# A change to a kernel

A Trainium2 kernel in Tile. Each change is traced through the code before it is run; then its result is given, and at the end why.

## The inputs

From the reference program:

~~~python
kernel_name = 'mk_prb_d1_jaxref_r2_013e1a'
_drawn_inputs = setup_inputs
def setup_inputs(seed: int=0):
    np.random.seed(seed)
    _w = jnp.asarray
    def _L0_attn_setup():
        import jax, jax.numpy as jnp
        import numpy as np
        H = 2048
        D = H // 4
        key = jax.random.key(seed)
        k1, k2, k3, k4, k5 = jax.random.split(key, 5)
        x = jax.random.normal(k1, (4, 2048, H), dtype=jnp.float32)
        s_in = 1.0 / np.sqrt(H)
        Wqkv = jax.random.normal(k2, (H, 3 * D), dtype=jnp.float32) * s_in
        bqkv = jax.random.normal(k3, (3 * D,), dtype=jnp.float32) * 0.01
        Wo = jax.random.normal(k4, (D, H), dtype=jnp.float32) * (1.0 / np.sqrt(D))
        bo = jax.random.normal(k5, (H,), dtype=jnp.float32) * 0.01
        return {'x': x, 'Wqkv': Wqkv, 'bqkv': bqkv, 'Wo': Wo, 'bo': bo}
    _L0_attn_in = _L0_attn_setup()
    def _L0_ffn_setup():
        import jax, jax.numpy as jnp
        import numpy as np
        IN_F = 2048
        OUT_F = 2048
        RANK = 8
        NUM_EXPERTS = 64
        TOP_K = 16
        ROUTER_DIM = 16
        ALPHA = 32
        SCALING = ALPHA / TOP_K
        BOTTLENECK = NUM_EXPERTS * RANK
        key = jax.random.key(seed)
        ks = jax.random.split(key, 5)
        x = jax.random.normal(ks[0], (4, 2048, IN_F), dtype=jnp.float32)
        bound_a = float(np.sqrt(6.0 / IN_F))
        A_w = jax.random.uniform(ks[1], (BOTTLENECK, IN_F), jnp.float32, -bound_a, bound_a)
        B_w = jax.random.normal(ks[2], (OUT_F, BOTTLENECK), dtype=jnp.float32) * 0.02
        Wq_w = jax.random.normal(ks[3], (ROUTER_DIM, IN_F), dtype=jnp.float32) * 0.02
        keys = jax.random.normal(ks[4], (NUM_EXPERTS, ROUTER_DIM), dtype=jnp.float32) * 0.01
        return {'x': x, 'A_w': A_w, 'B_w': B_w, 'Wq_w': Wq_w, 'keys': keys}
    _L0_ffn_in = _L0_ffn_setup()
    _d = {'L0_attn_x': _L0_attn_in['x'], 'L0_attn_Wqkv': _L0_attn_in['Wqkv'], 'L0_attn_bqkv': _L0_attn_in['bqkv'], 'L0_attn_Wo': _L0_attn_in['Wo'], 'L0_attn_bo': _L0_attn_in['bo'], 'L0_ffn_A_w': _L0_ffn_in['A_w'], 'L0_ffn_B_w': _L0_ffn_in['B_w'], 'L0_ffn_Wq_w': _L0_ffn_in['Wq_w'], 'L0_ffn_keys': _L0_ffn_in['keys']}
    _x0 = _d['L0_attn_x']
    _d['L0_attn_x'] = jax.random.normal(jax.random.fold_in(jax.random.key(seed), 1), (2, 2048, 2048), dtype=_x0.dtype)
    del _x0
    return _d
def setup_inputs(seed=0):
    import zlib
    import numpy as np
    out = dict(_drawn_inputs(seed))
    spreads = {}
    factors = {'L0_attn_bqkv': 5.802, 'L0_attn_bo': 5.737}
    for name, (base, spread) in spreads.items():
        noise = np.random.default_rng([zlib.crc32(name.encode()), seed]).standard_normal(out[name].shape)
        drawn = base * np.exp(spread * noise) if base else spread * noise
        out[name] = jnp.asarray(drawn.astype(out[name].dtype))
    for name, factor in factors.items():
        out[name] = (out[name] * factor).astype(out[name].dtype)
    return out
~~~

## The kernel

This version passes the check below. Parts that the changes do not touch are left out, as marked.

~~~python
from contextlib import ExitStack
import concourse.bass as bass
import concourse.tile as tile
from concourse import mybir
from concourse.masks import make_identity
from concourse._compat import with_exitstack
F32 = mybir.dt.float32
FR = mybir.dt.float32r
AF = mybir.ActivationFunctionType
ALU = mybir.AluOpType
AX = mybir.AxisListType
PSUM = bass.MemoryType.PSUM
DRAM = bass.MemoryType.DRAM
P = 128
C = 2048
NCH = C // P
D = 512
ND = D // P
NE = 64
RANK = 8
RD = 16
TOPK = 16
T = 512
NT = T // P
VH = (D + RD) // 2
# ... lines 26 to 32 stand in the diff
    def __init__(self, pool, *tags):
        self.pool, self.tags, self.n = pool, tags, 0
    def __call__(self, shape, dtype, name):
        t = self.tags[self.n % len(self.tags)]
        self.n += 1
        n = 1
        for k in shape[1:]:
            n *= k
        whole = self.pool.tile([shape[0], n], dtype, name=name, tag=t, bufs=1)
        flat = whole[:, :n]
        if len(shape) == 2:
            return flat
        axes = [f"a{j}" for j in range(len(shape) - 1)]
        sizes = dict(zip(axes[1:], shape[2:]))
        return flat.rearrange(f"p ({' '.join(axes)}) -> p {' '.join(axes)}", **sizes)
PASSES = ((1, 0), (0, 1), (0, 0))
@with_exitstack
def attn_ffn_kernel(ctx: ExitStack, tc, x, xT, wq, wv, wob, bqk, bv, bo, keysT, out):
    nc = tc.nc
    NTOK = x.shape[0]
    SEQ = 2048
    NB = NTOK // T
    BPB = SEQ // T
    NK = SEQ // P
    KC = 2 * ND
    HC = NCH // 2
    NFP = 6
    dram = ctx.enter_context(tc.tile_pool(name="scratch", bufs=1, space=DRAM))
    const = ctx.enter_context(tc.tile_pool(name="const", bufs=1))
    sb = ctx.enter_context(tc.tile_pool(name="sb", bufs=1))
# ... lines 63 to 65 left out
    def wide(*js):
        return Ring(sb, *(f"G{j}" for j in js))
    def half(*js):
        return Ring(sb, *(f"H{j}" for j in js))
    def mid(*js):
        return Ring(sb, *(f"h{j}" for j in js))
    order = [(f"B{j}", 1024) for j in range(37)] + [(f"G{j}", 17 * 64) for j in range(10)]
    order += [(f"h{j}", 9 * 64) for j in range(4)] + [(f"H{j}", 512) for j in range(9)]
    for tag, words in order:
        sb.tile([P, words], F32, name=f"slot{tag}", tag=tag, bufs=1)
    def acc():
        return psum.tile([P, T], F32, name="acc", tag="acc", bufs=7)
    def misc(shape=None):
        return psum.tile(shape or [P, T], F32, name="misc", tag="misc", bufs=1)
# ... lines 80 to 84 left out
    def behind(*keys):
        ctx_ = ExitStack()
        for k in keys:
            ctx_.enter_context(tc.issue_after(last[k].ins))
        return ctx_
    def split_hi(hi, src):
        nc.scalar.copy(hi, src)
    def split_lo(lo, src, hi, eng=None):
        return (eng or nc.vector).tensor_tensor(lo, src, raw(hi), ALU.subtract)
    def product(ps, st, mv, first, end):
        for n, (a_, b_) in enumerate(PASSES):
            last["pe"] = nc.tensor.matmul(
                ps, st(a_), mv(b_), start=first and n == 0, stop=end and n == 2
# ... lines 98 to 100 left out
    q_d = [scratch(f"q_d{i}_", ND) for i in range(NB)]
    k_d = [scratch(f"k_d{i}_", ND) for i in range(NB)]
    v_d = [scratch(f"v_d{i}_", NT) for i in range(NB)]
    oz_d = [dram.tile([2, ND, P, T], F32, name=f"oz_d{i}") for i in range(NB)]
    sq_d = [[dram.tile([P, HC * P], F32, name=f"sq_d{k}_{fp}") for fp in range(NFP)] for k in range(4)]
    sv_d = [[dram.tile([P, HC // 2, VH], F32, name=f"sv_d{k}_{g}") for g in range(2)] for k in range(4)]
    tw_d = [[dram.tile([P, 2, 2, T], F32, name=f"tw_d{p}_{kk}") for kk in range(ND)] for p in range(2)]
# ... lines 108 to 115 left out
        pending.clear()
    r_xh = big(*range(22))
    r_xs = big(22, 23, 24)
# ... lines 119 to 125 stand in the diff
    r_gT = half(3)
# ... lines 127 to 138 stand in the diff
    def rstd(dst, var, n):
        ve = const.tile([P, NT], F32, name="ve", bufs=2)
        nc.vector.tensor_scalar(ve[:, :n], var, EPS, None, ALU.add)
        nc.gpsimd.tensor_tensor(dst, ve[:, :n], nhalf[:, :n], ALU.pow)
    def row_stats(mv, xs, parts, st):
        for xt in xs:
            for h in range(xt.shape[1] // 512):
                nc.vector.bn_stats(st[:, parts, :], xt[:, h * 512 : (h + 1) * 512])
                parts += 1
        if parts == 4:
# ... lines 149 to 156 stand in the diff
                xs = r([P, cols], F32, "xs")
                r0 = i * T + t * P
# ... lines 159 to 164 stand in the diff
            pt = misc([2 * NT, P])
            nc.tensor.transpose(pt, mr.rearrange("p a t -> p (a t)"), ident)
            ts = const.tile([2 * NT, P], F32, name="ts", bufs=1)
            nc.scalar.copy(ts, pt)
            sd = dram.tile([2 * NT, P], F32, name=f"sd{i}")
            nc.sync.dma_start(sd, ts)
            mb = r_mb([P, 2, T], F32, "mb")
            nc.sync.dma_start(
                mb.rearrange("p a t -> p (a t)"),
                sd.rearrange("a b -> (a b)").unsqueeze(0).to_broadcast([P, 2 * T]),
            )
            out[i] = mb
        return [lambda t=t: rows(t) for t in range(NT)] + [finish_]
    mbs = {}
    def norm(i, mb):
        xn = []
        for c in range(NCH):
            xc = r_xc([P, T], F32, "xc")
            nc.sync.dma_start(xc, xT[c * P : (c + 1) * P, i * T : (i + 1) * T])
            nc.vector.tensor_tensor(xc, xc, mb[:, 0, :], ALU.subtract)
            nc.vector.tensor_tensor(xc, xc, mb[:, 1, :], ALU.mult)
            xh = r_xh([P, 2, T], FR, "xh")
            split_hi(xh[:, 0, :], xc)
            split_lo(xh[:, 1, :], xc, xh[:, 0, :])
            xn.append(xh)
        return xn
    def weights(src, shape, eng=None):
        ws = r_ws([P, *shape], F32, "ws")
        last["sp"] = nc.sync.dma_start(ws, src)
        wh = r_wh([P, 2, *shape], FR, "wh")
        split_hi(wh[:, 0], ws)
        last["dve"] = split_lo(wh[:, 1], ws, wh[:, 0], eng)
        return wh
    def values_out(i, t, h, r, qr, ps, u=None):
# ... lines 199 to 215 stand in the diff
        return weights(wv[h, ch, :, cc : cc + 2, :], [2, VH], eng)
    def router_in():
# ... lines 218 to 224 stand in the diff
            for c2 in range(NCH // 2):
                wh = wv_piece(h, c2)
                for cc in range(2):
                    c = 2 * c2 + cc
                    for t in range(NT):
                        sl = slice(t * P, (t + 1) * P)
                        product(
# ... lines 232 to 237 stand in the diff
        return qr
    def first_block():
        xs0 = [r_xs, r_xs, r_xs] + [big(j) for j in range(16, 21)]
        xn = [r_xh([P, 2, T], FR, "xh") for c in range(NCH)]
        rows, mv = {}, const.tile([P, NT, 2], F32, name="mv", bufs=2)
        rs = const.tile([P, NT], F32, name="rs")
        def load(t, cols):
            rows[t] = [xs0[2 * t + c]([P, 1024], F32, "xs") for c in range(2)]
            for c in range(2):
                for h in range(1024 // cols):
                    a = h * cols
                    nc.sync.dma_start(
                        rows[t][c][:, a : a + cols],
                        x[t * P : (t + 1) * P, c * 1024 + a : c * 1024 + a + cols],
                    )
        def normal(t):
            st = const.tile([P, 4, 6], F32, name="st6", bufs=2)
            row_stats(mv[:, t, :], rows[t], 0, st)
            rstd(rs[:, t : t + 1], mv[:, t, 1:2], 1)
        def scale(t):
            for c in range(2):
                for h in range(2):
                    v = rows[t][c][:, h * 512 : (h + 1) * 512]
                    nc.vector.tensor_scalar(
                        v, v, mv[:, t, 0:1], rs[:, t : t + 1], ALU.subtract, ALU.mult
                    )
        def turn(t, g0=0, g1=NCH // 4):
            sl = slice(t * P, (t + 1) * P)
            for g in range(g0, g1):
# ... lines 267 to 271 left out
                for part in range(2):
                    for j in range(4):
                        hi, lo = (xn[4 * g + j][:, a, sl] for a in range(2))
# ... lines 275 to 279 left out
        def piece(c2, h, eng=None):
# ... lines 281 to 303 left out
        ps = [acc() for t in range(NT)]
# ... lines 305 to 312 left out
        for c2 in range(3):
# ... lines 314 to 317 left out
        for c2 in range(3, N2):
# ... lines 319 to 325 left out
        qr = router_in()
# ... lines 327 to 329 left out
        for c2 in range(N2):
# ... lines 331 to 334 left out
        for c2 in range(N2):
# ... lines 336 to 339 left out
        ps = [acc() for t in range(NT)]
        for c2 in range(N2):
# ... lines 342 to 353 left out
    def choose(qT):
# ... lines 355 to 361 left out
        wk = r_wk([P, NT, NE], F32, "wk")
# ... lines 363 to 381 left out
    def gates(i, wk):
        pg = misc([P, NT // 2, P])
        for u in range(NT // 2):
            nc.tensor.transpose(
                pg[:, u, :], wk[:, 2 * u : 2 * u + 2, :].rearrange("p t e -> p (t e)"), ident
            )
        gT = r_gT([P, NT // 2, P], F32, "gT")
        nc.scalar.copy(gT, pg)
        gd = dram.tile([NE, RANK, T], F32, name=f"gd{i}")
        for t in range(NT):
            g = gT[NE * (t % 2) : NE * (t % 2 + 1), t // 2, :]
            nc.sync.dma_start(
                gd[:, :, t * P : (t + 1) * P], g.unsqueeze(1).to_broadcast([NE, RANK, P])
            )
        return gd.rearrange("e r t -> (e r) t")
# ... lines 397 to 400 left out
    def feature_out(i, f, ps, gx, u=None):
# ... lines 402 to 424 left out
    def ftile(i, f, xn, gx, then=None):
        ps = acc()
        kind, dc = divmod(f, ND)
        fh, n = divmod(dc, 2)
        whole = []
        for ch in range(2):
            w = r_wu([P, HC, P], F32, "wu")
            last["sp"] = nc.sync.dma_start(w.rearrange("p k f -> p (k f)"), wq[fh, ch, 2 * kind + n])
            whole.append(w)
            for c4 in range(2):
                ws = w[:, 4 * c4 : 4 * c4 + 4, :]
                wh = r_wh([P, 2, 4, P], FR, "wh")
                split_hi(wh[:, 0], ws)
                last["dve"] = split_lo(wh[:, 1], ws, wh[:, 0])
                for cc in range(4):
                    c = ch * HC + 4 * c4 + cc
                    product(
                        ps, lambda a: wh[:, a, cc, :], lambda b: xn[c][:, b, :],
                        c == 0, c == NCH - 1,
                    )
        flush()
        feature_out(i, f, ps, gx)
        return whole
    def four_sums(w00, w01, w10, w11, dst):
        tt = nc.gpsimd.tensor_tensor
        tt(w11, w10, w11, ALU.add)
        tt(w10, w00, w10, ALU.subtract)
        tt(w00, w11, w00, ALU.subtract)
        tt(w01, w01, w00, ALU.subtract)
        with behind("store"):
            for k, w in enumerate((w11, w00, w10, w01)):
                nc.sync.dma_start(dst(k), w)
    def value_sums_in(m):
        w = {}
        for fh in range(2):
            for ch in range(2):
                w[fh, ch] = r_ws([P, 2, VH], F32, "ws")
                nc.sync.dma_start(w[fh, ch], wv[fh, ch, :, 2 * m : 2 * m + 2, :])
        return w
    def value_sums(m, w):
        four_sums(
            w[0, 0], w[0, 1], w[1, 0], w[1, 1],
            lambda k: sv_d[k][m // 2][:, 2 * (m % 2) : 2 * (m % 2) + 2, :],
        )
# ... lines 469 to 478 stand in the diff
    pieces = [
        (j, ph, it, g)
        for j in PAIRS for ph in PHASES for it in ITEMS[ph] for g in range(2 if it == "V" else 1)
    ]
    ready = {}
    def fetch(n):
        if n >= len(pieces):
            return
        j, ph, it, g = pieces[n]
        w = WHERE[ph]
        if it == "V":
            shape = [P, HC // 2, VH]
            src = sv_d[w][g] if isinstance(w, int) else wv[w][:, 4 * g : 4 * g + 4, :]
        else:
            shape = [P, HC * P]
            src = sq_d[w][it] if isinstance(w, int) else wq[w][it]
        ws = r_pw(shape, F32, "pw")
        last["sp"] = nc.sync.dma_start(ws, src)
        hi, lo = (r_ph(shape, FR, "pw") for a in range(2))
# ... lines 498 to 504 stand in the diff
        def load(cp):
            t = big(group[cp])([P, 2, T], F32, "xq")
            c0 = (ch * HC + 2 * cp) * P
            i = 2 * j + a
            nc.sync.dma_start(
                t, xT[c0 : c0 + 2 * P, i * T : (i + 1) * T].rearrange("(k p) t -> p k t", p=P)
            )
# ... lines 512 to 518 stand in the diff
            [lambda cp=cp: norm(cp) for cp in range(NCP)],
        )
    def split_steps(j, ph, ch, a):
        def one(cp):
            t = xg[j, ch, a, cp]
            hi, lo = (r_t([P, 2, T], FR, "t") for k in range(2))
            split_hi(hi, t)
            split_lo(lo, t, hi)
            tsp[j, ph, cp] = hi, lo
        return [lambda cp=cp: one(cp) for cp in range(NCP)]
    def sum_steps(j, eng, to, x0, x1, op):
        def one(cp):
            eng.tensor_tensor(xg[(j, *to, cp)], xg[(j, *x0, cp)], xg[(j, *x1, cp)], op)
        return [lambda cp=cp: one(cp) for cp in range(NCP)]
    def mixed(*lists):
        n = max(map(len, lists))
        return [
            st for k in range(n) for ls in lists
            for st in ls[k * len(ls) // n : (k + 1) * len(ls) // n]
        ]
# ... lines 539 to 575 stand in the diff
        i0, i1 = 2 * j, 2 * j + 1
        if it == "V":
            t_of = [(t, p[:, :VH]) for t, p in enumerate(ps)]
            X_, Y_ = XV, YV
            if ph == "P1":
                X_[j] = r_xv([P, NT, VH], F32, "xv")
            if ph == "P5":
                Y_[j] = [r_yv([P, 2, VH], F32, "yv") for k in range(2)]
            x_at = lambda t: X_[j][:, t, :]
            y_at = lambda t: Y_[j][t // 2][:, t % 2, :]
        else:
            t_of = [(it, ps)]
            if ph == "P1" and it % 2 == 0:
                XU[j, it // 2] = r_xu([P, 2, T], F32, "xu")
            if ph == "P5" and it % 2 == 0:
                g = GROUPS[0 if j % 2 else 3]
                YU[j, it // 2] = big(g[it // 2])([P, 2, T], F32, "yu")
            x_at = lambda f: XU[j, f // 2][:, f % 2, :]
            y_at = lambda f: YU[j, f // 2][:, f % 2, :]
        def result(i, h, n, p, u):
            if it == "V":
                values_out(i, n, h, r_vs, qr, p, u)
            else:
                feature_out(i, ND * (n // 2) + 2 * h + n % 2, p, gx, u)
        if it == "V" and ph in ("P2", "P3"):
            for n, p in t_of:
                u = x_at(n) if ph == "P2" else y_at(n)
                nc.vector.tensor_tensor(qr[:, n, :RD], p[:, :RD], u[:, :RD], ALU.add)
# ... lines 604 to 619 left out
    def phase(j, ph, n):
        steps = beside(j, ph)
        ops = [tsp[j, ph, cp] for cp in range(NCP)]
        qr, gx = None, {}
        i = 2 * j + (ph in ("P3", "P7"))
        for m, it in enumerate(ITEMS[ph]):
            ps = [acc() for t in range(NT)] if it == "V" else acc()
            for g in range(2 if it == "V" else 1):
                w = ready.pop(n)
                n += 1
                if it != "V":
# ... lines 631 to 635 left out
                else:
                    for cc in range(HC // 2):
                        c = g * HC // 2 + cc
                        for t in range(NT):
                            sl = slice(t * P, (t + 1) * P)
                            product(
                                ps[t][:, :VH], lambda a: ops[c // 2][a][:, c % 2, sl],
                                lambda b: w[b][:, cc, :], c == 0, c == HC - 1,
                            )
                fetch(n + 1)
            flush()
# ... lines 647 to 669 stand in the diff
            nc.sync.dma_start(raw(t), k_d[b * BPB + kb][dc])
            kt[b, kb, dc] = t
    def load_q(blk):
        for dc in range(ND):
            t = r_qt([P, 2, T], FR, "qt")
            nc.sync.dma_start(raw(t), q_d[blk][dc])
            qt[blk, dc] = t
    xn, qr = first_block()
# ... lines 678 to 684 stand in the diff
            pairs = [(1, True), (0, False), (3, True), (2, False), (5, True), (4, False)]
# ... lines 686 to 696 stand in the diff
                if k == 1:
                    qT = router(qr)
                if k == 2:
                    wk = choose(qT)
                if k == 4:
                    gf = gates(i, wk)
            if f >= 2 * ND:
                gx[f - 2 * ND] = gate(gf, f - 2 * ND)
            with behind("sp", "pe"):
                for st in todo.get(k, []):
                    st()
            if k == 3 * ND - 1 and i == 0:
# ... lines 709 to 720 stand in the diff
            if fh == 1 and vsum:
                value_sums(*vsum)
# ... lines 723 to 729 stand in the diff
    r_yv = mid(2, 3)
    r_vs = mid(0, 1)
    r_ev = big(27, 28, 29, 9)
# ... lines 733 to 738 stand in the diff
                sA, sB, sC, sD = GROUPS
                r_kt = big(*sC, *sB, *T_SLOTS[:8])
                r_qt = big(*sD, 6, 7, 8, 9)
            if j == PAIRS[-1] and ph == "P4":
# ... lines 743 to 746 left out
    s_slots = [*sA, *T_SLOTS[8:], 27, 28]
    r_sp = big(*s_slots)
    r_M = half(0, 1)
    r_mt = half(2)
    r_mq = half(3)
    r_mbc = half(4)
# ... lines 753 to 759 stand in the diff
    ones = mid(2)([P, P], F32, "ones")
    nc.vector.memset(ones, 1.0)
    onesr = const.tile([P, P], FR, name="onesr")
    nc.scalar.copy(onesr, ones)
    NQ = T // 32
    mr32 = const.tile([P, 32], F32, name="mr32")
    nc.vector.memset(mr32, 0.0)
    mrT = const.tile([P, 32], F32, name="mrT")
    mhl = const.tile([32 + NQ, 32], FR, name="mhl")
    nc.vector.memset(raw(mhl), 0.0)
    pick = const.tile([32 + NQ, NQ], F32, name="pick")
    nc.vector.tensor_tensor(
        pick, ident[: 32 + NQ, :NQ], ident[: 32 + NQ, 32 : 32 + NQ], ALU.add
    )
    def score(s):
        blk, k = divmod(s, NK)
        b = blk // BPB
        ps = acc()
        sl = slice((k % NT) * P, (k % NT + 1) * P)
        for dc in range(ND):
            product(
                ps, lambda a: kt[b, k // NT, dc][:, a, sl], lambda c: qt[blk, dc][:, c, :],
                dc == 0, dc == ND - 1,
            )
        if s % 2 == 0:
            S[s + 1] = r_sp([P, 2, T], F32, "sp")
            st = S[s + 1][:, 0, :]
# ... lines 787 to 789 left out
        S[s] = st
# ... lines 791 to 795 left out
    def maxes(blk):
# ... lines 797 to 815 left out
        M[blk] = mq
    def spread(blk):
        pm = misc()
        nc.tensor.matmul(
            pm, onesr[: 32 + NQ], M[blk].rearrange("p a i -> p (a i)"), start=True, stop=True
        )
        M[blk] = r_mbc([P, T], F32, "mbc")
        nc.scalar.copy(M[blk], pm)
    def soft(s):
        blk, k = divmod(s, NK)
        st = S[s]
        nc.vector.tensor_tensor(st, st, M[blk], ALU.subtract)
        nc.scalar.activation(st, st, AF.Exp, scale=SCALE)
        ph = r_ph([P, 2, T], FR, "ph")
        split_hi(ph[:, 0, :], st)
        split_lo(ph[:, 1, :], st, ph[:, 0, :])
        pt_[s] = ph
        if k == 1:
            L[blk] = r_L([P, T], F32, "L")
            nc.vector.tensor_tensor(L[blk], S[s - 1], st, ALU.add)
        elif k > 1:
            nc.vector.tensor_tensor(L[blk], L[blk], st, ALU.add)
    def weigh(s):
        blk, k = divmod(s, NK)
        b = blk // BPB
        if k == 0:
# ... lines 842 to 867 stand in the diff
    NH = T // TH
    NA = TH // P
    tw, S_, U, xo, bo_bc = {}, {}, {}, {}, {}
    X = {}
    def combos(p, kk):
        w0, w1, t12 = (r_tw([P, 2, T], F32, "tw") for a in range(3))
        nc.sync.dma_start(w0, wob[:, kk, 2 * p : 2 * p + 2, :])
        nc.sync.dma_start(w1, wob[:, ND + kk, 2 * p : 2 * p + 2, :])
        nc.gpsimd.tensor_tensor(t12[:, 0, :], w0[:, 1, :], w0[:, 0, :], ALU.subtract)
        nc.gpsimd.tensor_tensor(t12[:, 1, :], w1[:, 1, :], t12[:, 0, :], ALU.subtract)
        nc.gpsimd.tensor_tensor(w1[:, 1, :], w1[:, 1, :], w0[:, 1, :], ALU.subtract)
        nc.gpsimd.tensor_tensor(w1[:, 0, :], t12[:, 1, :], w1[:, 0, :], ALU.subtract)
# ... lines 880 to 899 stand in the diff
            t = r_x([P, ND, TH], F32, "xz")
            nc.sync.dma_start(
                t, oz_d[2 * j + a][b, :, :, h * TH : (h + 1) * TH].rearrange("k p t -> p k t")
            )
            X[g, a, b] = t
    def stationary(q, step):
        g = q % (NB // 2 * NH)
        x = {(a, b): X[g, a, b] for a in range(2) for b in range(2)}
        if step == "P2":
            X[g, "S1"] = r_x([P, ND, TH], F32, "xz")
            nc.vector.tensor_tensor(X[g, "S1"], x[1, 0], x[1, 1], ALU.add)
        if step == "P6":
            nc.vector.tensor_tensor(x[1, 0], x[0, 0], x[1, 0], ALU.subtract)
            nc.vector.tensor_tensor(x[0, 0], X[g, "S1"], x[0, 0], ALU.subtract)
        if step == "P3":
            nc.vector.tensor_tensor(x[0, 1], x[0, 1], x[0, 0], ALU.subtract)
        src = {
            "P1": x[0, 0], "P2": x[0, 1], "P6": x[0, 0], "P5": X.get((g, "S1")),
            "P3": x[0, 1], "P7": x[1, 0], "P4": x[1, 1],
        }[step]
        hi, lo = (r_s([P, ND, TH], FR, "s") for a in range(2))
        split_hi(hi, src)
        split_lo(lo, src, hi)
        S_[q, step] = (hi, lo)
    def load_bo(p):
        t = r_bo([P, 2, T], F32, "bo_bc")
# ... lines 926 to 942 left out
    def finish(q, t, a, c, ps, op=ALU.add):
# ... lines 944 to 946 left out
    def multiply(q, step, t, ps=None):
        p = q // (NB // 2 * NH)
        sl = slice(t * P, (t + 1) * P)
        more = ps is not None
        ps = ps if more else acc()
        for kk in range(ND):
            st, mv = S_[q, step], tw[p, step, kk]
# ... lines 954 to 960 left out
    def combine(q, step, t, ps):
# ... lines 962 to 970 left out
        elif step == "P6":
            nc.vector.tensor_tensor(u, u, ps, ALU.add)
        elif step == "P5":
            if t == 0:
                unit[1] = r_u([P, NA, T], F32, "u")
            v = unit[1][:, t, :]
            nc.vector.tensor_tensor(v, u, ps, ALU.add)
            for a in range(2):
                nc.gpsimd.tensor_tensor(xo[q, t, a, 1], xo[q, t, a, 1], v, ALU.add)
        elif step == "P3":
            finish(q, t, 0, 1, ps)
        elif step == "P7":
            nc.vector.tensor_tensor(u, u, ps, ALU.add)
            nc.gpsimd.tensor_tensor(xo[q, t, 1, 0], xo[q, t, 1, 0], u, ALU.add)
            finish(q, t, 1, 1, ps)
        elif step == "P4":
            finish(q, t, 1, 0, ps, ALU.subtract)
    NG = NB // 2 * NH
    unit = {}
    jobs = [(q, step) for q in range(2 * NG) for step in STEPS]
    def ahead(n):
        if n >= len(jobs):
            return
        q, step = jobs[n]
        if step == "P1":
            load_x(q % NG) if q < 2 * NG else None
        stationary(q, step)
# ... lines 998 to 1004 stand in the diff
            score(s)
            if k == 3 and blk + 1 < NB:
                load_q(blk + 1)
            if blk % BPB == BPB - 1 and k % NT == NT - 1 and blk + 1 < NB:
                load_k(blk // BPB + 1, k // NT)
# ... lines 1010 to 1052 stand in the diff
            residual(q, t, 0, 0)
        bank = {}
# ... lines 1055 to 1061 stand in the diff
            for t in range(NA):
                ps = multiply(q, step, t, bank.get(t) if step == "P2" else None)
                if step == "P1":
                    bank[t] = ps
                combine(q, step, t, ps)
            if n + 3 + 7 * q >= 3:
# ... lines 1068 to 1077 stand in the diff
    from concourse.bass_utils import run_bass_kernel_spmd
    x = np.ascontiguousarray(inputs["L0_attn_x"]).reshape(-1, C)
    ntok = x.shape[0]
    wqkv = np.asarray(inputs["L0_attn_Wqkv"])
    bqkv = np.asarray(inputs["L0_attn_bqkv"])
# ... lines 1083 to 1085 left out
    stat = np.concatenate([wqkv[:, : 2 * D], a_t], axis=1)
    stat = stat.reshape(2, NCH // 2, P, 3, 2, 2, P).transpose(4, 0, 3, 5, 2, 1, 6)
    stat = stat.reshape(2, 2, 6, P, NCH // 2 * P)
    vr = np.concatenate([wq_t, wqkv[:, 2 * D :]], axis=1)
    vr = vr.reshape(2, NCH // 2, P, 2, VH).transpose(3, 0, 2, 1, 4)
    ob = np.concatenate([np.asarray(inputs["L0_attn_Wo"]), b_t], axis=0)
    ob = ob.reshape(2, 2, 2, P, C // T, T).transpose(3, 1, 0, 2, 4, 5)[:, :, ::-1]
    ob = ob.reshape(P, 2 * ND, C // T, T)
    data = {
        "x": x,
        "xT": x.T,
        "wq": stat,
# ... lines 1098 to 1104 stand in the diff
    data = {f"in_{k}": np.ascontiguousarray(v) for k, v in data.items()}
    nc = bacc.Bacc("TRN2", target_bir_lowering=False, num_devices=1, dynamic_dma_scratch_size=1024)
    args = [nc.dram_tensor(k, v.shape, mybir.dt.from_np(v.dtype), kind="ExternalInput").ap() for k, v in data.items()]
# ... lines 1108 to 1111 left out
    return np.asarray(r.results[0]["out_y"]).reshape(np.asarray(inputs["L0_attn_x"]).shape)
~~~

## The check

Each version is built for the chip and then run in the instruction-level simulator with its race detector on. The run must end, and the outputs must be finite and agree with the reference within bounds. A version can fail by a data race, a semaphore race, a deadlock, NaN or inf, wrong values, a read of memory that it has not written, or a refusal by the build. The simulator fills memory that was never written with NaN and refuses most reads of bytes that still belong to an earlier tile. Tile gives a tile its slot at its first write; tiles of one tag take their slots in the order in which the code first writes them, while other ready work may be reordered; a deadlock over slots is found when the kernel is built. The race detector takes semaphore waits and drains, with what follows from them, as order. Queue order serves between TensorE's matmuls and transposes, except in the row-tile case below; on another engine it does not order a compute instruction's write after an earlier compute instruction's read, whatever the distance. It also counts as data races, when nothing orders them, two engines on one PSUM bank and 32-partition quadrant, reads included; two matmuls from different row tiles of one tiling mode into one bank and quadrant; and two Pool instructions in which different Q7 cores both read or both write the same 16 partitions, the cores being counted from each operand's start partition. A wait on an engine's compute instruction covers its earlier compute instructions. Most reads of SBUF or PSUM bytes last written under another tensor's name are refused, padding included.

## Change 1, to the kernel above

~~~diff
--- before.py
+++ after.py
@@ -26,7 +26,7 @@
 EPS = 1e-5
 SCALE = 1.0 / (512.0 ** 0.5)
 LOW = -3.0e38
-LAG = 19
+LAG = 20
 def raw(ap):
     return ap.bitcast(F32)
 class Ring:
@@ -119,7 +119,7 @@
     r_mb = big(25, 26)
     r_ev = big(27, 28, 29)
     r_xc = Ring(sb, "H7", "H8", "B30", "B31")
-    r_wu = Ring(sb, "B34", "B35", "B36", "G8", "G9", "B32", "B33")
+    r_wu = Ring(sb, "B34", "B35", "G8", "G9", "B36", "B32", "B33")
     r_wh = wide(0, 1, 2, 3, 4, 5, 6, 7)
     r_ws = mid(0, 1, 2, 3)
     r_g = half(0, 1, 2)
@@ -127,12 +127,12 @@
     r_qT = half(3)
     r_sc = half(4)
     r_wk = half(5)
-    bv_bc = half(6)([P, D], F32, "bv_bc")
+    bv_sb = const.tile([P, ND], F32, name="bv_sb")
     kblk = const.tile([P, NT, NE], F32, name="kblk")
     bqk_sb = const.tile([P, 2 * ND], F32, name="bqk_sb")
     def constants():
         nc.sync.dma_start(bqk_sb, bqk)
-        nc.sync.dma_start(bv_bc, bv.to_broadcast([P, D]))
+        nc.sync.dma_start(bv_sb, bv)
         nc.gpsimd.memset(kblk, 0.0)
         for t in range(NT):
             nc.sync.dma_start(kblk[32 * t : 32 * t + RD, t, :], keysT)
@@ -149,8 +149,11 @@
             nc.vector.bn_aggr(mv, st)
         return parts
     def stats_steps(i, r, cols, out):
-        mv = const.tile([P, NT, 2], F32, name="mv", bufs=2)
+        part = {}
         def rows(t):
+            if t == 0:
+                part["mv"] = const.tile([P, NT, 2], F32, name="mv", bufs=2)
+            mv = part["mv"]
             st = const.tile([P, 4, 6], F32, name="st6", bufs=2)
             parts = 0
             for c in range(C // cols):
@@ -159,6 +162,7 @@
                 nc.sync.dma_start(xs, x[r0 : r0 + P, c * cols : (c + 1) * cols])
                 parts = row_stats(mv[:, t, :], [xs], parts, st)
         def finish_():
+            mv = part["mv"]
             mr = const.tile([P, 2, NT], F32, name="mr", bufs=2)
             nc.vector.tensor_copy(mr[:, 0, :], mv[:, :, 0])
             rstd(mr[:, 1, :], mv[:, :, 1], NT)
@@ -199,17 +203,15 @@
         n0 = RD if h == 0 else 0
         at = 0 if h == 0 else VH - RD
         vs = r([P, 2, VH], FR, "vs")
-        v = raw(vs[:, 1, :])
-        b = bv_bc[:, at : at + VH - n0]
         if u is None:
-            nc.vector.tensor_tensor(v[:, n0:], ps[:, n0:VH], b, ALU.add)
+            v = ps
             if h == 0:
                 nc.scalar.copy(qr[:, t, :RD], ps[:, :RD])
         else:
+            v = raw(vs[:, 1, :])
             nc.vector.tensor_tensor(v[:, n0:], ps[:, n0:VH], u[:, n0:], ALU.add)
-            nc.gpsimd.tensor_tensor(v[:, n0:], v[:, n0:], b, ALU.add)
-        split_hi(vs[:, 0, n0:], v[:, n0:])
-        split_lo(vs[:, 1, n0:], v[:, n0:], vs[:, 0, n0:])
+        split_hi(vs[:, 0, n0:], v[:, n0:VH])
+        split_lo(vs[:, 1, n0:], v[:, n0:VH], vs[:, 0, n0:])
         store(v_d[i][t][:, :, at : at + VH - n0], raw(vs[:, :, n0:]))
     def wv_piece(h, c2, eng=None):
         ch, cc = divmod(2 * c2, HC)
@@ -218,7 +220,7 @@
         qr = const.tile([P, NT, 32], F32, name="qr", bufs=1)
         nc.gpsimd.memset(qr, 0.0)
         return qr
-    def values(i, xn):
+    def values(i, xn, steps):
         qr = router_in()
         for h in range(2):
             ps = [acc() for t in range(NT)]
@@ -232,6 +234,9 @@
                             ps[t][:, :VH], lambda a: xn[c][:, a, sl], lambda b: wh[:, b, cc, :],
                             c == 0, c == NCH - 1,
                         )
+                if steps and c2 % 3 == 1:
+                    with behind("sp", "pe"):
+                        steps.pop(0)()
             flush()
             for t in range(NT):
                 values_out(i, t, h, r_ev, qr, ps[t])
@@ -469,10 +474,10 @@
     PHASES = ("P1", "P2", "P6", "P5", "P3", "P7", "P4")
     WHERE = {"P1": (0, 0), "P2": (0, 1), "P4": (1, 1), "P5": 0, "P6": 1, "P7": 2, "P3": 3}
     GROUPS = ((10, 11, 12, 13), (16, 17, 18, 19), (20, 21, 0, 1), (2, 3, 4, 5))
-    T_SLOTS = (14, 15, 30, 31, 22, 23, 24, 34, 35, 36, 32, 33)
+    T_SLOTS = (14, 15, 30, 31, 22, 23, 24, 36, 34, 35, 32, 33)
     PAIRS = range(1, NB // 2)
     NCP = HC // 2
-    xg, tsp, gfs = {}, {}, {}
+    xg, tsp, gfs, stat_steps = {}, {}, {}, {}
     ITEMS = {
         ph: ["V", *range(NFP)] if ph in ("P2", "P3") else [*range(NFP), "V"] for ph in PHASES
     }
@@ -498,7 +503,7 @@
         split_hi(hi, ws)
         last["dve"] = split_lo(lo, ws, hi)
         ready[n] = hi, lo
-    def x_steps(j, ch, a, eng=None):
+    def x_steps(j, ch, a):
         n = 2 * ch + a
         at = {0: 0, 2: 1, 1: 2, 3: 3}[n]
         group = GROUPS[at if j % 2 else 3 - at]
@@ -512,7 +517,7 @@
             xg[j, ch, a, cp] = t
         def norm(cp):
             t, mb = xg[j, ch, a, cp], mbs[2 * j + a]
-            (eng or nc.gpsimd).tensor_tensor(t, t, mb[:, 0:1, :].to_broadcast([P, 2, T]), ALU.subtract)
+            nc.vector.tensor_tensor(t, t, mb[:, 0:1, :].to_broadcast([P, 2, T]), ALU.subtract)
             nc.vector.tensor_tensor(t, t, mb[:, 1:2, :].to_broadcast([P, 2, T]), ALU.mult)
         return (
             [lambda cp=cp: load(cp) for cp in range(NCP)],
@@ -539,37 +544,42 @@
     def beside(j, ph):
         b00, b01, b10, b11 = (0, 0), (0, 1), (1, 0), (1, 1)
         more = j + 1 in PAIRS
+        s0, s1 = stat_steps.get(2 * j + 2), stat_steps.get(2 * j + 3)
         if ph == "P1":
+            t3 = sum_steps(j, nc.vector, b01, b11, b01, ALU.subtract)
             if j > PAIRS[0]:
-                return mixed(split_steps(j, "P2", *b10), x_steps(j, *b11)[1])
-            q = [x_steps(j, *b, nc.vector) for b in (b10, b01, b11)]
+                return mixed(
+                    split_steps(j, "P2", *b10), x_steps(j, *b01)[1], x_steps(j, *b11)[1], t3
+                )
+            q = [x_steps(j, *b) for b in (b10, b01, b11)]
             loads = [st for k in range(3) for st in q[k][0]]
             return loads + mixed(q[0][1], split_steps(j, "P2", *b10)) + mixed(q[1][1], q[2][1])
         if ph == "P2":
+            t3 = sum_steps(j, nc.vector, b01, b11, b01, ALU.subtract) if j == PAIRS[0] else []
             return mixed(
-                sum_steps(j, nc.vector, b01, b11, b01, ALU.subtract),
-                sum_steps(j, nc.vector, b00, b01, b00, ALU.add), split_steps(j, "P6", *b00),
+                t3, sum_steps(j, nc.vector, b00, b01, b00, ALU.add), split_steps(j, "P6", *b00)
             )
         if ph == "P6":
             return mixed(
                 sum_steps(j, nc.vector, b10, b10, b00, ALU.subtract),
                 sum_steps(j, nc.vector, b00, b11, b00, ALU.subtract), split_steps(j, "P5", *b00),
-                stats_steps(2 * j + 2, r_xr, 512, mbs) if more else [],
+                s0[:NT] if more else [],
             )
         if ph == "P5":
-            return mixed(
-                split_steps(j, "P3", *b11),
-                stats_steps(2 * j + 3, r_xr, 512, mbs) if more else [],
-            )
+            steps = mixed(split_steps(j, "P3", *b11), s1[:NT] if more else [])
+            return steps[:2] + s0[NT:] + steps[2:] if more else steps
         if ph == "P3":
             n = x_steps(j + 1, *b00) if more else ([], [])
-            return n[0] + mixed(split_steps(j, "P7", *b01), n[1])
+            steps = mixed(split_steps(j, "P7", *b01), n[1][:2])
+            return n[0] + (s1[NT:] if more else []) + steps
         if ph == "P7":
             n = x_steps(j + 1, *b10) if more else ([], [])
-            return n[0] + mixed(split_steps(j, "P4", *b10), n[1])
+            return n[0] + mixed(split_steps(j, "P4", *b10), n[1][:2])
         if more:
-            n = x_steps(j + 1, *b01)
-            return n[0] + x_steps(j + 1, *b11)[0] + mixed(split_steps(j + 1, "P1", *b00), n[1])
+            return (
+                x_steps(j + 1, *b01)[0] + x_steps(j + 1, *b11)[0] + x_steps(j + 1, *b00)[1][2:]
+                + mixed(split_steps(j + 1, "P1", *b00), x_steps(j + 1, *b10)[1][2:])
+            )
         return []
     XU, YU, XV, YV = {}, {}, {}, {}
     def phase_out(j, ph, it, ps, qr, gx):
@@ -647,23 +657,24 @@
             if it == "V" and ph in ("P2", "P3"):
                 qr = router_in()
             if it == NFP - 2:
+                if qr is not None:
+                    with behind("pe"):
+                        gfs[i] = gates(i, wk)
                 h = ph in ("P7", "P4")
                 gx = {2 * h + k: gate(gfs[i], 2 * h + k) for k in range(2)} if ph in ("P2", "P3", "P7", "P4") else {}
             phase_out(j, ph, it, ps, qr, gx)
-            if qr is not None and it in (0, 1, 3):
+            if qr is not None and it in (0, 1):
                 with behind("pe"):
                     if it == 0:
                         qT = router(qr)
-                    elif it == 1:
+                    else:
                         wk = choose(qT)
-                    else:
-                        gfs[i] = gates(i, wk)
             for st in steps[m * len(steps) // 7 : (m + 1) * len(steps) // 7]:
                 with behind("sp", "pe", "dve"):
                     st()
         return n
     NSTEP = NB * NK
-    kt, qt, S, pt_, M, L, av = {}, {}, {}, {}, {}, {}, {}
+    kt, qt, S, pt_, M, L, av, rl_ = {}, {}, {}, {}, {}, {}, {}, {}
     def load_k(b, kb):
         for dc in range(ND):
             t = r_kt([P, 2, T], FR, "kt")
@@ -678,7 +689,8 @@
     tile_of = lambda fp, fh: ND * (fp // 2) + 2 * fh + fp % 2
     for i in range(2):
         if i:
-            qr = values(i, xn)
+            s2 = stats_steps(2, r_xs, 1024, mbs)
+            qr = values(i, xn, s2[:NT])
         nxt, gx, held, vsum = None, {}, {}, None
         pairs = [(0, True), (1, False), (2, True), (3, False), (4, True), (5, False)]
         if i:
@@ -686,11 +698,11 @@
         order = [(fp, fh, summed) for fp, summed in pairs for fh in range(2)]
         todo = {}
         if i == 0:
-            s1, s2 = stats_steps(1, r_xs, 1024, mbs), stats_steps(2, r_xs, 1024, mbs)
-            todo = {3: s1[:2], 4: s1[2:4], 6: s1[4:], 7: s2[:2], 8: s2[2:4], 10: s2[4:]}
+            s1 = stats_steps(1, r_xs, 1024, mbs)
+            todo = {3: s1[:2], 4: s1[2:4], 7: s1[4:]}
         else:
             s3, q = stats_steps(3, r_xs, 1024, mbs), x_steps(1, 0, 0)
-            todo = {1: s3[:2], 2: s3[2:4], 4: s3[4:] + q[0], 6: q[1]}
+            todo = {1: s3[:2] + s2[4:], 2: s3[2:4], 4: q[0], 5: s3[4:], 6: q[1][:2], 7: q[1][2:]}
         for k, (fp, fh, summed) in enumerate(order):
             f = tile_of(fp, fh)
             with behind("pe"):
@@ -709,12 +721,12 @@
                 nxt = norm(1, mbs[1])
             if k == 8 and i:
                 r_t = big(*T_SLOTS)
+            if (i, k) in ((0, 6), (1, 2), (1, 6), (1, 10)):
+                m = 0 if i == 0 else 1 + k // 4
+                vsum = m, value_sums_in(m)
+            held[fh] = ftile(i, f, xn, gx)
             if k >= 8 and i:
                 split_steps(1, "P1", 0, 0)[k - 8]()
-            if not summed and fh == 0 and (i == 0 or k < 4):
-                m = k // 4 + 3 * i
-                vsum = m, value_sums_in(m)
-            held[fh] = ftile(i, f, xn, gx)
             if fh == 1 and summed:
                 flat = lambda w: w.rearrange("p k f -> p (k f)")
                 four_sums(*(flat(w) for w in held[0] + held[1]), lambda n: sq_d[n][fp])
@@ -723,7 +735,7 @@
                 vsum = None
         xn = nxt
     r_ph = wide(0, 1, 2, 3, 4, 5)
-    r_pw = wide(7, 8, 9)
+    r_pw = wide(8, 9, 7)
     r_xr = half(7, 8)
     r_xu = big(6, 7, 8)
     r_xv = wide(6)
@@ -733,6 +745,8 @@
     fetch(0)
     fetch(1)
     n = 0
+    for b in range(4, NB):
+        stat_steps[b] = stats_steps(b, r_xr, 512, mbs)
     for j in PAIRS:
         for ph in PHASES:
             if j == PAIRS[-1] and ph == "P7":
@@ -753,7 +767,7 @@
     r_L = half(5, 6)
     r_rl = half(7)
     r_ot = half(8)
-    r_oo = mid(0, 1)
+    r_oo = mid(0, 1, 2)
     r_tw = Ring(sb, "B25", "B26", "B29", "G8", "G9")
     r_ph = wide(0, 1, 2, 3)
     r_vt = wide(4, 5, 6, 7)
@@ -842,26 +856,28 @@
             av[blk] = [acc() for d in range(ND)]
         vt = r_vt([P, 2, D], FR, "vt")
         last["sp"] = nc.sync.dma_start(raw(vt), v_d[b * BPB + k // NT][k % NT])
-        if k == NK - 1:
-            lh, ll = r_ot([P, T], FR, "ls"), mid(3)([P, T], FR, "ls")
-            split_hi(lh, L[blk])
-            split_lo(ll, L[blk], lh)
         ph = pt_[s]
         for d in range(ND):
-            if k == NK - 1 and d == 1:
-                pl = misc()
-                nc.tensor.matmul(pl, onesr, ll, start=True, stop=False)
-                nc.tensor.matmul(pl, onesr, lh, start=False, stop=True)
-                rl = r_rl([P, T], F32, "rl")
-                nc.vector.reciprocal(rl, pl)
             sl = slice(d * P, (d + 1) * P)
             product(
                 av[blk][d], lambda a: vt[:, a, sl], lambda c: ph[:, c, :], k == 0, k == NK - 1
             )
+        if k == NK - 2:
+            lh, ll = r_ot([P, T], FR, "ls"), mid(3)([P, T], FR, "ls")
+            split_hi(lh, L[blk])
+            split_lo(ll, L[blk], lh)
+            with behind("pe"):
+                pl = misc()
+                nc.tensor.matmul(pl, onesr, ll, start=True, stop=False)
+                nc.tensor.matmul(pl, onesr, lh, start=False, stop=True)
+            rl_[blk] = r_rl([P, T], F32, "rl")
+            nc.vector.reciprocal(rl_[blk], pl)
         if k == NK - 1:
+            rl = rl_[blk]
             for d in range(ND):
                 ot = r_oo([P, T], F32, "ot")
                 nc.vector.tensor_tensor(ot, av[blk][d], rl, ALU.mult)
+                nc.scalar.activation(ot, ot, AF.Identity, bias=bv_sb[:, d : d + 1])
                 nc.sync.dma_start(oz_at(blk, 1, d), ot)
     STEPS = ("P1", "P2", "P6", "P5", "P3", "P7", "P4")
     TH = 256
@@ -880,20 +896,24 @@
         store(tw_d[p][kk][:, 0], t12)
         store(tw_d[p][kk][:, 1], w1)
     def moving(p, step, kk):
-        ws = r_wo([P, 2, T], F32, "wo")
-        n = 2 * p
-        if step in ("P1", "P2", "P3"):
-            k0, c = {"P1": (kk, n), "P2": (ND + kk, n), "P3": (ND + kk, n + 1)}[step]
-            nc.sync.dma_start(ws, wob[:, k0 : k0 + 2, c, :])
-        else:
-            a, b = {"P5": (0, 0), "P6": (0, 1), "P4": (1, 0), "P7": (1, 1)}[step]
+        def load():
+            ws = tw[p, step, kk] = r_wo([P, 2, T], F32, "wo")
+            n = 2 * p
+            if step in ("P1", "P2", "P3"):
+                k0, c = {"P1": (kk, n), "P2": (ND + kk, n), "P3": (ND + kk, n + 1)}[step]
+                nc.sync.dma_start(ws, wob[:, k0 : k0 + 2, c, :])
+            else:
+                a, b = {"P5": (0, 0), "P6": (0, 1), "P4": (1, 0), "P7": (1, 1)}[step]
+                for k in range(2):
+                    nc.sync.dma_start(ws[:, k, :], tw_d[p][kk + k][:, a, b, :])
+        def split():
+            ws = tw[p, step, kk]
+            hi, lo = (r_tm[STEPS.index(step)]([P, 2, T], FR, "wb") for k in range(2))
+            split_hi(hi, ws)
+            split_lo(lo, ws, hi)
             for k in range(2):
-                nc.sync.dma_start(ws[:, k, :], tw_d[p][kk + k][:, a, b, :])
-        hi, lo = (r_tm[STEPS.index(step)]([P, 2, T], FR, "wb") for k in range(2))
-        split_hi(hi, ws)
-        split_lo(lo, ws, hi)
-        for k in range(2):
-            tw[p, step, kk + k] = hi[:, k, :], lo[:, k, :]
+                tw[p, step, kk + k] = hi[:, k, :], lo[:, k, :]
+        return load, split
     def load_x(g):
         j, h = divmod(g, NH)
         for a, b in ((0, 0), (0, 1), (1, 0), (1, 1)):
@@ -998,7 +1018,6 @@
     flush()
     for kb in range(2, BPB):
         load_k(0, kb)
-    plan = [(step, kk) for step in STEPS for kk in range(ND)]
     for s in range(NSTEP + LAG):
         blk, k = divmod(s, NK)
         if s < NSTEP:
@@ -1010,43 +1029,49 @@
         if s % 8 == 3 and pending:
             with behind("sp"):
                 flush()
-        if LAG < s < LAG + 8 * 2 * ND and s % 8 == 4:
+        if LAG <= s < LAG + 8 * 2 * ND and s % 8 == 4:
             n = (s - LAG) // 8
             with behind("sp"):
                 combos(n // ND, n % ND)
         if 1 <= blk <= NB:
             if k == 0:
                 maxes(blk - 1)
-            if k == 1:
-                spread(blk - 1)
-        if 0 <= s - LAG + 1 < NSTEP:
-            soft(s - LAG + 1)
+            if k == (1 if blk < NB else 2):
+                with behind("pe"):
+                    spread(blk - 1)
+        if 0 <= s - LAG + 2 < NSTEP:
+            soft(s - LAG + 2)
         if 0 <= s - LAG < NSTEP:
             weigh(s - LAG)
-        e = s - NSTEP - 2
-        if e == 0:
+        e = s - NSTEP
+        if e == -12:
             def slots_of(tags):
                 return Ring(sb, *tags)
             kt_, qt_ = list(r_kt.tags), list(r_qt.tags)
             st_ = list(r_sp.tags)
-            late = [*r_ph.tags, *r_vt.tags]
-            r_x = slots_of(["B25", "B26", "B29", qt_[6], qt_[7], late[5]])
+            st_ = st_[4:] + st_[:4]
+            vt_ = list(r_vt.tags)
+            r_x = slots_of(["B25", "B26", *qt_[6:], *st_[:2]])
+            r_u = slots_of(st_[2:5])
             r_s = slots_of(qt_[:6])
-            slots = kt_ + st_[3:] + late[:5]
+            slots = kt_ + st_[5:] + list(r_ph.tags) + vt_[:3]
             r_tm = [slots_of(slots[4 * n : 4 * n + 4]) for n in range(len(STEPS))]
-            r_wo = slots_of(late[6:8])
-            r_bo = wide(8, 9)
-            r_u = slots_of(st_[:3])
-            r_xo = Ring(sb, "h2", "H3", "H4", "H5", "H6", "H7", "H8", "h3")
-        if 0 <= e < 16 and e % 2 == 0:
-            moving(0, *plan[e])
-        if e == 4:
+            r_wo = Ring(sb, "G9", "B29")
+            r_bo = Ring(sb, "G8", vt_[3])
+            r_xo = half(0, 1, 2, 3, 4, 5, 6, 7)
+        if e in (-12, -8, -4, 0):
+            for kk in range(0, ND, 2):
+                with behind("sp"):
+                    for part in moving(0, STEPS[e // 4 + 3], kk):
+                        part()
+        if e == 2:
             load_bo(0)
             ahead(0)
-        if e == 9:
+        if e == 7:
             ahead(1)
-        if e == 13:
+        if e == 12:
             ahead(2)
+    more = []
     for q in range(2 * NG):
         p = q // NG
         for t in range(NA):
@@ -1055,7 +1080,8 @@
         for n, step in enumerate(STEPS):
             if q == 0 and 1 <= n <= 3:
                 for kk in range(0, ND, 2):
-                    moving(0, STEPS[n + 3], kk)
+                    for part in moving(0, STEPS[n + 3], kk):
+                        part()
             if n < 3:
                 for t in range(NA):
                     residual(q, t, *((0, 1), (1, 1), (1, 0))[n])
@@ -1068,10 +1094,13 @@
                 ahead(7 * q + n + 3)
             if q == NG - 1 and n == 0:
                 load_bo(1)
-            m = n + 7 * q - 7 * (NG - 1) - 1
-            if 0 <= m < 7:
-                for kk in range(0, ND, 2):
-                    moving(1, STEPS[m], kk)
+            m = n + 7 * q - 7 * (NG - 1)
+            if 0 <= m <= 7:
+                for _, split in more:
+                    split()
+                more = [moving(1, STEPS[m], kk) for kk in range(0, ND, 2)] if m < 7 else []
+                for load, _ in more:
+                    load()
 def kernel(**inputs):
     import numpy as np
     import concourse.bacc as bacc
@@ -1098,7 +1127,7 @@
         "wv": vr,
         "wob": ob,
         "bqk": bqkv[: 2 * D].reshape(2 * ND, P).T,
-        "bv": bqkv[2 * D :].reshape(1, D),
+        "bv": bqkv[2 * D :].reshape(ND, P).T,
         "bo": np.asarray(inputs["L0_attn_bo"]).reshape(1, C),
         "keysT": np.asarray(inputs["L0_ffn_keys"]).T,
     }
~~~

### Trace

1. Hunks in order.
- `LAG` 19→20. `r_wu` ring reordered over the same tags (B34, B35, G8, G9, B36, B32, B33).
- `bv_bc` (H6) is replaced by `bv_sb` [128,4] in const.
- `stats_steps` creates `mv` at row 0.
- `values_out` drops the bias and splits straight from PSUM when `u` is None.
- `values` takes interleaved steps.
- `T_SLOTS` moves 36 and 34. `x_steps` subtracts on Vector. `beside` is rescheduled.
- `gates` moves to item 4. The value sums move. The block-1 split follows `ftile`.
- `r_pw` is reordered and `stat_steps` is built once.
- `r_oo` has three slots. `weigh` computes the row sum at k=14 and adds the bias at the end.
- `moving` is split into load and split. The tail rings are rebuilt at s=116. `more` holds deferred work. Host `bv` layout changes.

2. Bias algebra. v without bv gives sum(p·v)/L, and the weights sum to 1, so adding bv afterwards is equal. V columns are h=0: 264-16=248 at 0, and h=1: 264 at 248, so they are in natural order. `av[blk][d]` holds features d*128..d*128+127 on partitions, and host `reshape(ND, P).T` puts bv[d*128+p] at [p,d]. `bias=bv_sb[:, d : d + 1]` matches and is [P,1] fp32. It is written by `constants()` under its own name.

3. `values_out` with `v = ps`. Scalar copies ps to FR hi, then Vector subtracts with one PSUM input and one SBUF input, which is legal. Could both engines sit on one bank together? `split_lo` reads hi, so it waits for the copy. The `qr` copy is on Scalar and a tracked read of the same tile, so Tile orders the pair. `v[:, n0:VH]` has width 248 or 264, matching the destination.

4. `mv` lifetimes, bufs=2. In i=1, s2 rows run in `values`: c2=1,4,7 for each h gives six chances for four rows. Then todo[1] is s3 rows 0,1 followed by s2's finish, so two `mv` are live. In the phases, P6 runs s0 rows, and P5 runs split, s1 row 0, s0 finish; again two. Closed.

5. `r_mb` (B25, B26): mb1→B25, mb2→B26, mb3→B25 at k=5 after norm(1) ended in i=0, mb4→B26 in P5 of pair 1. Readers of mb2 are b00 (k=6,7) and b10 (P1), all earlier in code. mb5 is in P3, after mb3's readers in P1. For pair 2, b00's first norms run in P3 and need mb4, which P5 finished.

6. `beside` data order, pair 2. P3: two b00 norms. P7: two b10 norms. P4: b00 norms [2:], then the P1 splits of b00 mixed with b10's rest. P1: per cp, split b10, norm b01, norm b11, t3 = b11-b01, correctly ordered. P2: b00+=t3, with t3 absent (empty list), and `mixed` tolerates length 0. Pair 1 does t3 in P2 after P1's norms. For the last pair `s0` and `s1` are None but guarded by `more`; `stat_steps` keys are 4..7, and j=1,2 need 4..7.

7. `r_wu` against `T_SLOTS`. In i=1, allocation is 24+2k: k=8→B32,B33; 9→B34,B35; 10→G8,G9; 11→B36,B32. Splits take 14,15 / 30,31 / 22,23 / 24,36. The last takes B36 after ftile 11, hence the move after `ftile`. fetch(0) takes G8, free after ftile 10. V weight pieces are 4*264=1056 words ≤ 1088.

8. Value sums: (0,6)→0, (1,2)→1, (1,6)→2, (1,10)→3; the consumer fires at k=7,3,7,11 with fh==1. All four m are written before `sv_d` is needed in P5.

9. Gates at item 4: `wk` is set at item 1, gates precede `gate(gfs[i], ...)`, and P7/P4 reuse gfs[2j+1]/gfs[2j]. Correct.

10. Attention. Soft index is s-20+2=s-18, as before (s-19+1). S has 10 slots for 20 scores: score(s) even reuses s-20 and s-19, softened at s-2 and s-1. `ph`: soft(s-18) takes the slot of s-22, weighed at s-2; four slots suffice. For M, spread(b) at s=16(b+1)+1 precedes soft(16b-1), which still reads M[b-1] in the single slot H4. Does that hang? The Vector subtract needs nothing of the new copy, so the copy simply takes its slot after release, while `behind("pe")` ties the matmul only to earlier PE work. For the last block spread is at s=130, before soft(112) at s=130.

11. Row sum at k=14: soft is then at k=16, so L already holds k=15. The misc order is spread (1 or 2), pl (s≡2, after spread). `rl_[blk]` is read at k=15 and reused a block later. The pl pair starts and stops in its own bank.

12. Combos: s=20,28,...,76 give n=0..7; 84 is excluded. Eight runs.

13. Tail at e=-12 (s=116, k=4). `kt_` slots 0..3 hold kt[1,0], whose last score is s=115. e=-8: slots 4..7, last s=119. e=-4: slots 8..11, last 123. e=0: 12..15, last 127. STEPS indices are 0,1,2,3. `r_wo` on G9, B29: combos' tiles were flushed by s=83.

14. Ring totals: kt 16 + `st_[5:]` 5 + ph 4 + vt 3 = 28 = 7*4. r_x has 6 (B25, B26, 8, 9, 34, 35). r_u has 32, 33, 27. r_s has six qt slots. At e=2 block 7's q is finished. Slot 34 held s=108,109 (tile 54, position 4), softened by s=127, and S1 takes it at e=7. r_xo H0..H7 does not overlap these. r_bo has G8 and G7, disjoint from r_tm.

15. Deferred `more`: m=0..6 on q=NG-1, m=7 on q=NG, n=0. Split of step m-1 comes after p=0's last multiply of that step. STEPS[0] for p=1 splits at m=1, long before q=NG. Step 6 splits at m=7, before its use at n=6. Splits precede the next two loads in the two-slot ring. The local `more` in `beside` and `multiply` shadows harmlessly.

16. Space: slots 151552+43520+9216+18432=222720 bytes of 229376; with 1024 scratch, about 5,500 remain. Printed const tiles come to about 4.0 KB including onesr, kblk, qr, ts and a 512-byte ident. `bv_sb` adds 32. The const tiles of `choose` are not printed, so the total is not closed exactly, but growth is tiny.

17. Weighing: no fault followed to an end. The riskiest new access is `moving` writing kt slots while scores still run; it closes by the `kt_` order and the e values -12, -8, -4, 0. The single-slot max broadcast and the unseen const total leave residual risk. The forecast is a pass.

Verdict before the run: it passes the check (chance of passing: 83 in 100).

### Result

The version passed the check. It also gave the right result on a Trainium2 chip.

## Why change 1 passed

A near version deadlocked:

~~~text
DeadlockException: Deadlock detected!
Tile qr_5510 (needed by I-5511, InstMemset from kernel.py::217) is waiting for a slot of tag 'qr' (without tag= or offset=, a tile's tag is its name) of pool 'const' (bufs=1); all of that tag's slots are held by qr_4300.
Tile wu_3720 (needed by I-3721, InstDMACopy from kernel.py::433) is waiting for a slot of tag 'B36' of pool 'sb' (bufs=1); all of that tag's slots are held by t_3716.
Tile pw_3836 (needed by I-3837, InstDMACopy from kernel.py::497) is waiting for a slot of tag 'G7' of pool 'sb' (bufs=1); all of that tag's slots are held by wh_3769.
[cut]
~~~

From that version to this one:

~~~diff
--- before.py
+++ after.py
@@ -150,6 +150,9 @@
         return parts
     def stats_steps(i, r, cols, out):
-        mv = const.tile([P, NT, 2], F32, name="mv", bufs=2)
+        part = {}
         def rows(t):
+            if t == 0:
+                part["mv"] = const.tile([P, NT, 2], F32, name="mv", bufs=2)
+            mv = part["mv"]
             st = const.tile([P, 4, 6], F32, name="st6", bufs=2)
             parts = 0
@@ -160,4 +163,5 @@
                 parts = row_stats(mv[:, t, :], [xs], parts, st)
         def finish_():
+            mv = part["mv"]
             mr = const.tile([P, 2, NT], F32, name="mr", bufs=2)
             nc.vector.tensor_copy(mr[:, 0, :], mv[:, :, 0])
@@ -718,10 +722,10 @@
             if k == 8 and i:
                 r_t = big(*T_SLOTS)
-            if k >= 8 and i:
-                split_steps(1, "P1", 0, 0)[k - 8]()
             if (i, k) in ((0, 6), (1, 2), (1, 6), (1, 10)):
                 m = 0 if i == 0 else 1 + k // 4
                 vsum = m, value_sums_in(m)
             held[fh] = ftile(i, f, xn, gx)
+            if k >= 8 and i:
+                split_steps(1, "P1", 0, 0)[k - 8]()
             if fh == 1 and summed:
                 flat = lambda w: w.rearrange("p k f -> p (k f)")
@@ -1026,5 +1030,5 @@
             with behind("sp"):
                 flush()
-        if LAG < s < LAG + 8 * 2 * ND and s % 8 == 4:
+        if LAG <= s < LAG + 8 * 2 * ND and s % 8 == 4:
             n = (s - LAG) // 8
             with behind("sp"):
~~~

The tightest place is tag B36 in block 1. `T_SLOTS` gives the four P1 splits B14/B15, B30/B31, B22/B23 and B24/B36. The reordered `r_wu` gives `ftile` B32/B33, B34/B35, G8/G9 and, at k=11, B36/B32. So both the fourth split and the first weight load of the last `ftile` use B36.

In this version `held[fh] = ftile(i, f, xn, gx)` comes first. `wu` takes B36, its hi and lo splits release it (the products read `wh`), and the split's `t` follows.

The near version ran the split before `ftile`, and its message shows the result: `wu_3720` waits for B36, "held by t_3716". That `t` is read by the P1 products, whose `acc` tiles the code first writes after that of the k=11 products. Those products need `wh` tiles split from the waiting `wu`, so the slot is never freed.

The rule comes from Tile's slot order: tiles of one tag are first written in code order, and a slot returns only after its last reader. The G7 wait (`pw_3836` behind `wh_3769`) and the `qr_5510` wait are likely consequences, since they concern later work. The message does not spell out the whole cycle.

The other new tail and PSUM accesses are covered by this version's simulator pass and, separately, by its correct chip run.

The trace in hindsight. The forecast was right. Step 7 decided it: it assigned "11→B36,B32" to the weights and "24,36" to the fourth split, and tied this to the move after `ftile`, exactly the pair the message names. Step 17 then put the main risk in the `kt` slots rather than B36, a ranking the near version's deadlock does not support. Step 8 is false in one detail: `sv_d` is first needed in P6, where `WHERE` gives 1, and P6 comes before P5 in `PHASES`. Its conclusion stands, because all four sums are issued in blocks 0 and 1, before the phases begin. Step 16 rested on the unprinted const tiles of `choose`; the successful build settles that space doubt. The single-slot max broadcast doubt of steps 10 and 17 is settled too, because no slot deadlock was found.

To carry over. When two rings share a tag and a long-lived tile's first write moves relative to a short-lived one, count both rings at that iteration and check that the tile read only by later TensorE work takes the shared slot last.
